# A change to a kernel

A Trainium2 kernel in raw Bass. Each change is traced through the code before it is run; then its result is given, and at the end why.

## The inputs

From the reference program:

~~~python
kernel_name = 'mk_gnn_resnorm_d4_gnn_r8_a627c1'
~~~

The reference program's inputs, by name, type and shape:

~~~text
x: float32 [6250, 48]
src: int32 [206250]
dst: int32 [206250]
edge_attr_40: float32 [206250, 40]
edge_type_8: int32 [206250]
edge_weight: float32 [206250]
edge_weight1: float32 [206250, 1]
node_type_119: int32 [6250]
node_vec: float32 [6250]
L0_gnn_weight1: float32 [8, 48, 48]
L0_gnn_weight2: float32 [8, 48, 48]
L0_gnn_bias1: float32 [48]
L0_gnn_bias2: float32 [48]
L3_gnn_W1: float32 [48, 40]
L3_gnn_b1: float32 [48]
L3_gnn_W2: float32 [48, 48]
L3_gnn_b2: float32 [48]
L3_gnn_emb: float32 [119, 32]
L3_gnn_adaptW: float32 [32, 32]
L3_gnn_gamma: float32 [48]
L3_gnn_beta: float32 [48]
~~~

## The kernel

This version passes the check below. Parts that the changes do not touch are left out, as marked.

~~~python
from contextlib import ExitStack
import numpy as np
import concourse.bass as bass
from concourse import mybir
F32 = mybir.dt.float32
BF16 = mybir.dt.bfloat16
I32 = mybir.dt.int32
U16 = mybir.dt.uint16
ALU = mybir.AluOpType
ACT = mybir.ActivationFunctionType
AX_X = mybir.AxisListType.X
PE_ONLY = (mybir.EngineType.PE,)
DVE_ONLY = (mybir.EngineType.DVE,)
ACT_ONLY = (mybir.EngineType.Activation,)
P = 128
N_NODES, FEAT, N_EDGES = 6250, 48, 206250
RELS, ATTR, EMB = 8, 40, 32
N_BUCKETS = -(-N_NODES // P)
SLOTS = N_BUCKETS + 1
# ... lines 20 to 22 left out
TILES_IN = -(-N_EDGES // P)
GROUP = 8
GROUPS = -(-(TILES_IN + N_BUCKETS) // GROUP)
TILES = GROUPS * GROUP
QUAD = 4
QUADS_IN = TILES_IN // QUAD
QUADS = TILES // QUAD
assert QUADS_IN * QUAD == TILES_IN
BANK = 512
ACC_W = 50
PER_BANK = BANK // ACC_W
ACC_BANKS = SLOTS // PER_BANK
assert ACC_BANKS * PER_BANK == SLOTS
REC = 52
R_CW, R_LO, R_DST = FEAT, FEAT + 1, FEAT + 2
META = 4
M_LO, M_IDX, M_SRC, M_NORM = range(META)
X3_MJ, X3_EMB = FEAT, FEAT + 1
X3_W = FEAT + 1 + EMB
RING = 4
RECS = 8
SPAN = 2
CHUNK = 2
CHUNKS = SLOTS // CHUNK
PAIRS = RELS // 2
CUTOFF, LN_EPS = 6.0, 1e-5
# ... lines 49 to 55 stand in the diff
            return ctx.enter_context(nc.sbuf_tensor(name, shape, dt))
        def sem(name):
            return ctx.enter_context(nc.semaphore(name))
        def dram(name, shape, dt=F32):
            return nc.dram_tensor(name, shape, dt, kind="Internal").ap()
# ... lines 61 to 63 left out
        x3_table = dram("x3_table", (NODES, X3_W))
        emb_table = dram("emb_table", (P, 2 * EMB))
        by_dst = dram("by_dst", (TILES * P, META))
        by_src = dram("by_src", (TILES * P, REC))
        ident = sb("ident", [P, P])
        before = sb("before", [P, P])
        upto = sb("upto", [P, P])
        iota = sb("iota", [P, SPAN * P])
        iota_b = sb("iota_b", [P, SPAN * P], BF16)
        ones = sb("ones", [P, P])
        zeros_b = sb("zeros_b", [P, BANK], BF16)
        default = sb("default", [P, GROUP * REC])
# ... lines 76 to 80 left out
        b2r = sb("b2r", [P, FEAT])
        embT = sb("embT", [EMB, P])
        adaptT = sb("adaptT", [EMB, EMB])
        emb_rows = sb("emb_rows", [P, 2 * EMB])
        rw1 = sb("rw1", [FEAT, PAIRS, 2 * FEAT])
# ... lines 86 to 91 stand in the diff
        zeros_c = sb("zeros_c", [P, 1])
        halfpi = sb("halfpi", [P, 1])
        big = sb("big", [P, 4 * TILES_IN])
        src_i = big[:, 0:TILES_IN].bitcast(I32)
        dst_i = sb("dst_i", [P, TILES_IN], I32)
        until_sorted = sb("until_sorted", [P, 2 * TILES_IN])
        cw = until_sorted[:, 0:TILES_IN]
        lo_src = until_sorted[:, TILES_IN:2 * TILES_IN]
        embs = until_sorted[:, 0:SLOTS * 2 * EMB].rearrange("p (b w) -> p b w", w=2 * EMB)
        row_dst = sb("row_dst", [P, TILES_IN], I32)
        row_src = sb("row_src", [P, TILES_IN], I32)
        bucket = sb("bucket", [P, TILES_IN], BF16)
        hit = big[:, TILES_IN:2 * TILES_IN].bitcast(U16).rearrange("p (s t) -> p s t", s=2)
        count = big[:, 2 * TILES_IN:3 * TILES_IN]
        scratch = big[:, 3 * TILES_IN:4 * TILES_IN]
        assert 4 * TILES_IN >= SLOTS * P
# ... lines 108 to 110 left out
        meta_b = sb("meta_b", [P, TILES, META])
        small = sb("small", [P, 8, SLOTS])
        small_i = sb("small_i", [P, SLOTS], I32)
        at_table = sb("at_table", [P, TILES], I32)
        flag = sb("flag", [P, 1], I32)
        X = sb("X", [P, SLOTS, FEAT])
        V = sb("V", [P, SLOTS, FEAT])
# ... lines 118 to 121 left out
        dinv = sb("dinv", [P, SLOTS])
        seg_max = sb("seg_max", [P, SLOTS])
        ring = sb("ring", [P, RING, GROUP, X3_W])
        ex = sb("ex", [P, 2, QUAD, SPAN * P])
# ... lines 126 to 129 left out
        W = sb("W", [P, 2, QUAD, SPAN * P])
        W_g = W[:, :, :, :].rearrange("p s j (h n) -> p s (j h) n", n=P)
        hot = row_dst[:, 0:QUAD * SPAN * P].bitcast(BF16).rearrange("p (s j n) -> p s j n", s=2, j=QUAD)
        hot_lo = sb("hot_lo", [P, 2, QUAD, P], BF16)
# ... lines 134 to 139 left out
        bt = free[:, TILES:2 * TILES]
        tens = free[:, 2 * TILES:3 * TILES]
        bt_i = free[:, 3 * TILES:4 * TILES].bitcast(I32)
        red = sb("red", [P, 2, QUAD, SPAN])
        hi_hot = sb("hi_hot", [P, 2, QUAD, SLOTS], BF16)
        ps = ctx.enter_context(nc.psum_tensor("ps", [P, 8 * BANK], F32))
        def bank(i, n=BANK, parts=P, at=0):
            return ps[0:parts, i * BANK + at:i * BANK + at + n]
# ... lines 148 to 164 left out
        s_dve = sem("s_dve")
        s_cosarg = sem("s_cosarg")
        s_cos = sem("s_cos")
# ... lines 168 to 181 left out
        s_gat = [sem(f"s_gat{i}") for i in range(RING)]
        s_w = sem("s_w")
        s_used = sem("s_used")
# ... lines 185 to 195 left out
        s_degh = sem("s_degh")
        s_deg = sem("s_deg")
        s_mask = sem("s_mask")
        s_mval = sem("s_mval")
        s_mT = sem("s_mT")
        s_red = sem("s_red")
        s_maxd = sem("s_maxd")
        s_diag = sem("s_diag")
        s_bc = sem("s_bc")
        s_bcc = sem("s_bcc")
# ... lines 206 to 212 stand in the diff
        s_ei = sem("s_ei")
        s_eir = sem("s_eir")
        s_out = sem("s_out")
        block = ctx.enter_context(nc.Block())
# ... lines 217 to 232 stand in the diff
        wgt_2 = big[:, 2320:2320 + 2 * GROUP].rearrange("p (s j) -> p s j", s=2)
# ... lines 234 to 240 stand in the diff
        def _(sp):
            def const(dst, src):
                sp.dma_start(dst, src).then_inc(s_const, 16)
                n_const[0] += 16
            sp.dma_start(dst_i[:, :], A["dst"]).then_inc(s_edges, 16)
            sp.dma_start(count_i, A["etype"]).then_inc(s_edges, 16)
            sp.dma_start(src_i, A["src"]).then_inc(s_edges, 16)
            sp.dma_start(scratch, A["norm"]).then_inc(s_edges, 16)
            sp.dma_start(cw, A["dist"]).then_inc(s_edges, 16)
            const(ident[:, :], A["const"][0])
            const(before[:, :], A["const"][1])
            const(upto[:, :], A["const"][2])
            for h in range(SPAN):
                const(iota[:, h * P:(h + 1) * P], A["const"][3 + h])
            const(first[:, :], A["const"][3 + SPAN])
# ... lines 256 to 272 left out
            sp.wait_ge(s_set, 1)
# ... lines 274 to 276 left out
            sp.dma_start(node_z[:, :], A["node_z"]).then_inc(s_node, 16)
            sp.dma_start(node_mj[:, :], A["node_mj"]).then_inc(s_node, 16)
            for c in range(CHUNKS):
                if c >= 2:
                    sp.wait_ge(s_h1p, c - 1)
                sp.dma_start(xT[:, c % 2, :], A["xT"][:, c * CHUNK * P:(c + 1) * CHUNK * P]) \
                    .then_inc(s_xT[c % 2], 16)
                if c >= 1:
                    for n in range((c - 1) * CHUNK, c * CHUNK):
                        sp.wait_ge(s_h2, n + 1)
                        sp.dma_start(h2_table[n * P * RELS:(n + 1) * P * RELS, :].rearrange("(p r) w -> p (r w)", r=RELS),
                                     h2[:, n % 2, :]).then_inc(s_h2w[n % 2], 16)
            for n in range((CHUNKS - 1) * CHUNK, SLOTS):
                sp.wait_ge(s_h2, n + 1)
                sp.dma_start(h2_table[n * P * RELS:(n + 1) * P * RELS, :].rearrange("(p r) w -> p (r w)", r=RELS),
                             h2[:, n % 2, :]).then_inc(s_h2w[n % 2], 16)
            sp.wait_ge(s_embs, 1)
            sp.dma_start(emb_table, emb_rows[:, :]).then_inc(s_embw, 16)
            dv = by_src.rearrange("(g p j) w -> p g (j w)", p=P, j=GROUP)
            sp.dma_start(dv, default[:, None, :].to_broadcast([P, GROUPS, GROUP * REC])).then_inc(s_init, 16)
            sp.wait_ge(s_plan[1], 1)
            sp.dma_start(X[:, :, :], A["x"]).then_inc(s_node, 16)
            for c in range(-(-QUADS_IN // 2)):
                n = min(2, QUADS_IN - 2 * c)
                if c >= 2:
                    sp.wait_ge(s_sp, 2 * (c - 1))
                sp.dma_start(attr[:, c % 2, 0:n * QUAD * P], A["attrT"][:, 2 * c * QUAD * P:(2 * c + n) * QUAD * P]) \
                    .then_inc(s_attr[c % 2], 16)
            sp.wait_ge(s_tab, 1)
            sp.dma_start(table_v(x1_table), X[:, :, :]).then_inc(s_tabw, 16)
            for i in range(RECS):
                sp.wait_ge(s_sc[i], 16 * QUAD * len(range(i, QUADS_IN, RECS)))
            for j in range(GROUP):
                sp.dma_start(meta_a[:, :, :].rearrange("p (g j) w -> p g j w", j=GROUP)[:, :, j, :],
                             by_src_v[:, :, j, FEAT:REC]).then_inc(s_m2, 16)
            for i in range(2):
                sp.wait_ge(s_tab, 2 + i)
                sp.dma_start(table_v(y_table[i]), V[:, :, :]).then_inc(s_tabw, 16)
            sp.wait_ge(s_tab, 4)
# ... lines 316 to 324 stand in the diff
            sp.dma_start(A["out"][full * P:N_NODES, :], X[0:N_NODES - full * P, full, :]).then_inc(s_out, 16)
            sp.wait_ge(s_out, 32)
        @block.gpsimd
        def _(pool):
            meta_b_i = meta_b[:, :, :].bitcast(I32)
            meta_a_i = meta_a[:, :, :].bitcast(I32)
            pool.wait_ge(s_flag, 1)
            halves = (slice(0, GROUPS // 2), slice(GROUPS // 2, GROUPS))
            with pool.If(pool.value_load(flag[0:1, 0:1], min_val=0, max_val=1)):
                for h in halves:
                    pool.dma_start(by_dst_v[:, h, :], default_meta[:, None, :].to_broadcast([P, GROUPS // 2, GROUP * META])) \
# ... lines 336 to 338 left out
                for t in range(TILES_IN):
                    pool.indirect_dma_start(by_dst, bass.IndirectOffsetOnAxis(ap=row_dst[:, t:t + 1], axis=0),
                                            meta_b[:, t, :], None).then_inc(s_s1, 16)
# ... lines 342 to 347 left out
            def gather(k, table, width, index):
                for g in range(GROUPS):
                    gg = k * GROUPS + g
                    if gg >= RING:
                        pool.wait_ge(s_used, 2 * (gg - RING + 1))
                    for j in range(GROUP):
                        pool.indirect_dma_start(ring[:, gg % RING, j, 0:width], None, table,
                                                bass.IndirectOffsetOnAxis(ap=index(g * GROUP + j), axis=0)) \
                            .then_inc(s_gat[gg % RING], 16)
            for i in range(2):
                pool.wait_ge(s_h2w[i], 16 * SLOTS // 2)
# ... lines 359 to 361 left out
            for q in range(QUADS_IN):
                pool.wait_ge(s_rec, q + 1)
                for j in range(QUAD):
                    t = q * QUAD + j
                    pool.indirect_dma_start(by_src, bass.IndirectOffsetOnAxis(ap=row_src[:, t:t + 1], axis=0),
# ... lines 367 to 369 left out
            pool.wait_ge(s_small, QUADS_IN)
            pool.wait_ge(s_degh, QUADS_IN)
            for b in range(SLOTS):
                pool.indirect_dma_start(embs[:, b, :], None, emb_table,
                                        bass.IndirectOffsetOnAxis(ap=node_z[:, b:b + 1], axis=0)).then_inc(s_embg, 16)
# ... lines 375 to 377 left out
            by_s = lambda t: meta_a_i[:, t, R_DST - FEAT:R_DST - FEAT + 1]
            pool.wait_ge(s_tabw, 32)
            gather(2, y_table[0], FEAT, by_s)
            pool.wait_ge(s_tabw, 48)
            gather(3, y_table[1], FEAT, by_s)
# ... lines 383 to 389 stand in the diff
        @block.tensor
        def _(pe):
            pe.wait_ge(s_const, n_const[0])
            pe.wait_ge(s_set, 4)
            pe.matmul(bank(7, EMB), embT[:, :], adaptT[:, :], start=True, stop=True).then_inc(s_embp, 1)
            pe.transpose(bank(7, EMB, at=64), embT[:, :], ident[0:EMB, 0:EMB]).then_inc(s_embp, 1)
            pe.wait_ge(s_b0in, 1)
            for i in range(4):
                mm = pe.matmul(bank(i, ICH), first[:, :], count[:, i * ICH:(i + 1) * ICH], start=True, stop=True)
            mm.then_inc(s_b0, 1)
            def relation_chunk(c):
# ... lines 401 to 403 left out
                for q in range(PAIRS):
                    mm = pe.matmul(bank(5 + q // 2, CHUNK * P, 2 * FEAT, (q % 2) * CHUNK * P), rw1[:, q, :],
                                   xT[:, c % 2, :], start=True, stop=True)
                mm.then_inc(s_h1p, 1)
                pe.wait_ge(s_h1, 2 * (c + 1))
                for i in range(CHUNK):
# ... lines 410 to 414 left out
                    for q in range(PAIRS):
                        mm = pe.matmul(bank(7 if n % 2 else 4, 2 * FEAT, P, q * 2 * FEAT), h1[:, q, i * P:(i + 1) * P],
                                       rw2[:, q, :], start=True, stop=True)
                    mm.then_inc(s_h2p, 1)
# ... lines 419 to 421 left out
            pe.matmul(bank(3, 1), ones[:, :], small[:, 6, 0:1], start=True, stop=True).then_inc(s_flagp, 1)
            def plan_sums(o):
                pe.wait_ge(s_tot[o], 1)
                tot = small[:, 0, 0:N_BUCKETS]
                pe.matmul(bank(5, N_BUCKETS), before[:, :], tot, start=True, stop=True)
                pe.matmul(bank(5, N_BUCKETS, at=64), ones[:, :], tot, start=True, stop=True)
                pe.matmul(bank(5, 1, N_BUCKETS, at=128), tot, ones[:, 0:1], start=True, stop=True).then_inc(s_pre[o], 1)
                pe.wait_ge(s_nt[o], 1)
                pe.matmul(bank(5, 1, N_BUCKETS, at=130), upto[0:N_BUCKETS, 0:N_BUCKETS], small[0:N_BUCKETS, 4, 0:1],
                          start=True, stop=True).then_inc(s_end[o], 1)
                for i in range(4):
                    pe.wait_ge(s_cmp[o], i + 1)
                    pe.matmul(bank(6, TCH), ones[0:N_BUCKETS, :], started[:, i * TCH:(i + 1) * TCH],
                              start=True, stop=True).then_inc(s_bt[o], 1)
            pe.wait_ge(s_flag, 1)
            with pe.If(pe.value_load(flag[0:1, 0:1], min_val=0, max_val=1)):
                plan_sums(0)
            pe.wait_ge(s_order, 1)
            def zero_acc():
# ... lines 441 to 452 stand in the diff
                        for h, regs in enumerate((here, after)):
                            mm = pe.matmul(ps[:, bass.ds(regs[t], width)], W[:, i, j, h * P:(h + 1) * P],
# ... lines 455 to 473 stand in the diff
            zero_acc()
            for g in range(GROUPS):
# ... lines 476 to 483 stand in the diff
                    c = q // 2
                    if q % 2 == 0:
                        pe.wait_ge(s_attr[c % 2], 16 * (c // 2 + 1))
                    if q >= 2:
                        pe.wait_ge(s_s, q - 1)
                    pe.matmul(bank(5 + q % 2, QUAD * P, FEAT), w1T[:, :],
# ... lines 490 to 492 left out
                if 0 <= r < QUADS_IN:
                    pe.wait_ge(s_s, r + 1)
                    if r >= 2:
                        pe.wait_ge(s_rec, r - 1)
                    for j in range(QUAD):
# ... lines 498 to 518 stand in the diff
                sum_quads(1, g, FEAT + 1)
            for k in (2, 3):
# ... lines 521 to 549 stand in the diff
            act.wait_ge(s_set, 4)
            for c in range(CHUNKS):
                act.wait_ge(s_h1p, c + 1)
                if c >= 1:
                    act.wait_ge(s_h2p, CHUNK * c)
                for i in range(2):
# ... lines 556 to 563 stand in the diff
                ap = ap[:, :, :] if name == "exp" else ap
# ... lines 565 to 571 stand in the diff
                    act.wait_ge(s_sp, q + 1)
                    if q >= 2:
                        act.wait_ge(s_gp, q - 1)
                    act.activation(sT[:, q % 2, :], bank(5 + q % 2, QUAD * P, FEAT), ACT.Silu,
                                   bias=b1c[:, 0:1]).then_inc(s_s, 1)
                    if q >= RECS:
                        act.wait_ge(s_sc[q % RECS], 16 * QUAD * (q // RECS))
                    ts = slice(q * QUAD, (q + 1) * QUAD)
# ... lines 580 to 608 stand in the diff
            serve()
            serve()
            for g in range(GROUPS):
                for i in range(2):
                    act.wait_ge(s_ohp, 2 * g + i + 1)
                    act.activation(oh_T[:, g % 2, 4 * i:4 * i + 4, :],
                                   bank(5 + i).rearrange("p (j n) -> p j n", j=4), ACT.Copy).then_inc(s_ohT, 1)
            serve()
            serve()
        @block.vector
        def _(dve):
            chain = [0]
            def link(ins):
                chain[0] += 1
                ins.then_inc(s_dve, 1)
                dve.wait_ge(s_dve, chain[0])
# ... lines 625 to 630 left out
            dve.tensor_copy(iota_b[:, :], iota[:, :]).then_inc(s_set, 1)
# ... lines 632 to 634 left out
            dve.tensor_copy(emb_rows[:, EMB:2 * EMB], bank(7, EMB)).then_inc(s_embs, 1)
# ... lines 636 to 646 left out
            for i in range(4):
                ts = slice(i * ICH, (i + 1) * ICH)
                dve.tensor_copy(bt[:, ts], bank(i, ICH))
                last = dve.scalar_tensor_tensor(meta_b[:, ts, M_LO], bank(i, ICH), -float(P), dst_i[:, ts],
                                                ALU.mult, ALU.add)
            link(last)
            link(dve.memset(bt[:, TILES_IN:TILES], float(N_BUCKETS - 1)))
            def columns(row, after, link):
                link(dve.tensor_scalar(bt_i, bt, float(after), 205.0, ALU.add, ALU.mult))
                link(dve.tensor_scalar(bt_i, bt_i, 11, None, ALU.logical_shift_right))
                link(dve.tensor_copy(tens, bt_i))
                link(dve.tensor_scalar(tens, tens, float(BANK - PER_BANK * ACC_W), float(after * ACC_W),
                                       ALU.mult, ALU.add))
                r = slice(row, row + 1)
                link(dve.scalar_tensor_tensor(at_table[r, :], bt[r, :], float(ACC_W), tens[r, :], ALU.mult, ALU.add))
# ... lines 662 to 669 stand in the diff
            link(dve.tensor_scalar(small[:, 6, 1:2], small[:, 6, 1:2], 0.0, None, ALU.is_lt))
            dve.tensor_tensor(small[:, 6, 0:1], small[:, 6, 0:1], small[:, 6, 1:2], ALU.add).then_inc(s_flagin, 1)
            for n in range(SLOTS):
                if n == 1:
                    dst_columns(link)
# ... lines 675 to 677 left out
                dve.tensor_copy(h2[:, n % 2, :], bank(7 if n % 2 else 4, RELS * FEAT)).then_inc(s_h2, 1)
            dve.wait_ge(s_flagp, 1)
            dve.tensor_scalar(flag[:, :], bank(3, 1), 0.5, None, ALU.is_gt).then_inc(s_flag, 1)
            def split(key, lo_out, link):
                link(dve.tensor_scalar(scratch_i, key, P.bit_length() - 1, None, ALU.logical_shift_right))
                yield
                link(dve.tensor_copy(bucket[:, :], scratch_i))
# ... lines 685 to 689 left out
            def totals(o, link):
# ... lines 691 to 694 left out
                dve.tensor_copy(small[:, 1, 0:N_BUCKETS], small[:, 0, 0:N_BUCKETS]).then_inc(s_tot[o], 1)
            def tables(o, link):
# ... lines 697 to 710 left out
                dve.tensor_copy(small[0:N_BUCKETS, 4, 0:1], one).then_inc(s_nt[o], 1)
# ... lines 712 to 723 left out
            def ranks(o, rows, link):
# ... lines 725 to 742 left out
                dve.tensor_tensor(rows, scratch_i, count_i, ALU.bitwise_or).then_inc(s_plan[o], 1)
                dve.wait_ge(s_plan[o], 1)
            def cutoff(link):
# ... lines 746 to 763 left out
                dve.tensor_tensor(cw, cw, count, ALU.min).then_inc(s_cosarg, 1)
                yield
                dve.wait_ge(s_cos, 1)
# ... lines 767 to 785 left out
            def asked():
                ask[0] += 1
                dve.wait_ge(s_sr, ask[0])
            def bc(ap):
                return ap[:, :, None].to_broadcast([P, SLOTS, FEAT])
            def layernorm(out, last=None):
# ... lines 792 to 798 left out
                dve.tensor_scalar(mean, mean, 1.0 / FEAT, LN_EPS, ALU.mult, ALU.add).then_inc(s_sq, 1)
# ... lines 800 to 806 left out
            def weights(k):
                for g in range(GROUPS):
                    gg = k * GROUPS + g
                    dve.wait_ge(s_used, 2 * (gg - 1))
                    for j in range(GROUP):
                        last = dve.tensor_scalar(W_g[:, gg % 2, j, :], iota[:, 0:P],
                                                 meta_a[:, g * GROUP + j, R_LO - FEAT:R_LO - FEAT + 1], None,
                                                 ALU.is_equal)
                    last.then_inc(s_w, 2)
            dve.wait_ge(s_order, 1)
            dve.tensor_copy(red[:, 0, 0:1, 0], zeros_c[:, 0:1]).then_inc(s_epi, 1)
            early = [split(src_i, lo_src, link), cutoff(link), totals(1, link)]
            late = [ranks(1, row_src[:, :], link)]
            def steps(queue, n):
                while queue and n > 0:
                    try:
                        next(queue[0])
# ... lines 824 to 829 stand in the diff
                    if q >= 2:
                        dve.wait_ge(s_used, q - 1)
                    for j in range(QUAD):
                        t = q * QUAD + j
# ... lines 834 to 839 stand in the diff
                    steps(early, 1000)
# ... lines 841 to 857 stand in the diff
                last = dve.tensor_tensor(banks(V)[:, k], acc[:, k, :, 0:FEAT],
                                         rb2[:, None, :].to_broadcast([P, PER_BANK, FEAT]), ALU.add)
            last.then_inc(s_epi, 1)
            dve.wait_ge(s_epi, 2)
            link(dve.scalar_tensor_tensor(V[:, :, :], V[:, :, :], 0.0, X[:, :, :], ALU.max, ALU.add))
# ... lines 863 to 883 stand in the diff
                    dve.wait_ge(s_small, r + 1)
# ... lines 885 to 907 stand in the diff
                for j in range(QUAD):
                    last = dve.tensor_scalar(hot[:, q % 2, j, :], iota_b[:, :],
                                             meta_b[:, q * QUAD + j, M_LO:M_LO + 1], None, ALU.is_equal)
                link(last)
                dve.wait_ge(s_ex, q + 1)
                dve.scalar_tensor_tensor(W[:, q % 2, :, :], ex[:, q % 2, :, :], 1.0, hot[:, q % 2, :, :],
                                         ALU.min, ALU.mult).then_inc(s_w, 1)
            dve.wait_ge(s_used, 4 * GROUPS)
            link(dve.tensor_scalar(small[:, 5, :].rearrange("p (k s) -> p k s", k=ACC_BANKS), acc[:, :, :, FEAT],
                                   1e-30, None, ALU.max))
            link(dve.reciprocal(small[:, 5, :], small[:, 5, :]))
            for k in range(ACC_BANKS):
                inv = small[:, 5, k * PER_BANK:(k + 1) * PER_BANK]
                last = dve.tensor_tensor(banks(V)[:, k], acc[:, k, :, 0:FEAT],
                                         inv[:, :, None].to_broadcast([P, PER_BANK, FEAT]), ALU.mult)
            last.then_inc(s_epi, 1)
            dve.wait_ge(s_epi, 3)
            dve.tensor_scalar(Q[:, :, :], V[:, :, :], 0.0, None, ALU.min).then_inc(s_sq, 1)
# ... lines 926 to 930 left out
            dve.tensor_tensor(V[:, :, :], X[:, :, :], bc(dinv[:, :]), ALU.mult).then_inc(s_tab, 1)
            dve.wait_ge(s_m2, 16 * GROUP)
            for k in (2, 3):
                weights(k)
                dve.wait_ge(s_used, 2 * (k + 1) * GROUPS)
                dve.wait_ge(s_tabw, 16 * k)
                dve.wait_ge(s_tab, k)
                for i in range(ACC_BANKS):
                    last = dve.tensor_tensor(banks(V)[:, i], acc[:, i, :, 0:FEAT], banks(V)[:, i], ALU.add)
                last.then_inc(s_epi, 1)
                dve.wait_ge(s_epi, k + 2)
                link(dve.tensor_tensor(V[:, :, :], V[:, :, :], bc(dinv[:, :]), ALU.mult))
                if k == 2:
                    dve.tensor_tensor(V[:, :, :], V[:, :, :], bc(dinv[:, :]), ALU.mult).then_inc(s_tab, 1)
            link(dve.tensor_tensor(V[:, :, :], V[:, :, :], X[:, :, :], ALU.add))
            layernorm(X[:, :, :])
            dve.wait_ge(s_embg, 16 * SLOTS)
            for k in range(ACC_BANKS):
                last = dve.tensor_copy(emb_of_v[:, k, :, 0:EMB], embs[:, k * PER_BANK:(k + 1) * PER_BANK, 0:EMB])
            link(last)
# ... lines 951 to 979 stand in the diff
                dve.tensor_tensor(m, m, wgt[:, :, None].to_broadcast(full), ALU.mult).then_inc(s_w, 2)
            dve.wait_ge(s_used, 10 * GROUPS)
            link(dve.tensor_scalar(small[:, 5, :].rearrange("p (k s) -> p k s", k=ACC_BANKS), acc[:, :, :, FEAT],
                                   1e-8, None, ALU.max))
            link(dve.reciprocal(small[:, 5, :], small[:, 5, :]))
            for k in range(ACC_BANKS):
                inv = small[:, 5, k * PER_BANK:(k + 1) * PER_BANK]
                last = dve.tensor_tensor(banks(V)[:, k], acc[:, k, :, 0:FEAT],
                                         inv[:, :, None].to_broadcast([P, PER_BANK, FEAT]), ALU.mult)
            link(last)
            link(dve.tensor_tensor(V[:, :, :], V[:, :, :], X[:, :, :], ALU.add))
            layernorm(V[:, :, :])
            row = [P, SLOTS, FEAT]
            link(dve.tensor_tensor(V[:, :, :], V[:, :, :], gamma[:, None, :].to_broadcast(row), ALU.mult))
            link(dve.tensor_tensor(V[:, :, :], V[:, :, :], beta[:, None, :].to_broadcast(row), ALU.add))
            link(dve.tensor_tensor(V[:, :, :], V[:, :, :], X[:, :, :], ALU.add))
            layernorm(X[:, :, :])
            dve.tensor_copy(red[:, 0, 0:1, 0], zeros_c[:, 0:1]).then_inc(s_tab, 1)
def kernel(**inputs):
# ... lines 999 to 1020 left out
    arrays = {
# ... lines 1022 to 1032 left out
        "const": np.stack([np.eye(P, dtype=f), (i[:, None] < i[None, :]).astype(f),
                           (i[:, None] <= i[None, :]).astype(f)]
                          + [np.tile((h * P + i).astype(f), (P, 1)) for h in range(SPAN)]
                          + [np.tile((i == 0).astype(f)[:, None], (1, P))]),
        "tile_no": np.tile(np.arange(TILES, dtype=f), (N_BUCKETS, 1)),
        "default": default_rec.reshape(P, GROUP * REC),
        "default_meta": np.tile(np.array([-1, 0, 0, 0], f), (P, GROUP)),
# ... lines 1040 to 1048 left out
~~~

## The check

Each version is built for the chip and then run in the instruction-level simulator with its race detector on. The run must end, and the outputs must be finite and agree with the reference within bounds. A version can fail by a data race, a semaphore race, a deadlock, NaN or inf, wrong values, a read of memory that it has not written, or a refusal by the build. The simulator fills memory that was never written with NaN and refuses most reads of bytes that still belong to an earlier tile.

## Change 1, to the kernel above

~~~diff
--- before.py
+++ after.py
@@ -49,7 +49,7 @@
 NEG = -float(2.0 ** 126)
 TCH = TILES // 4
 ICH = TILES_IN // 4
-AT_DST, AT_SRC, AT_NEXT, AT_MAX = 0, 32, 64, 96
+AT_DST, AT_SRC, AT_NEXT, AT_BUCKET = 0, 32, 64, 96
 def build(nc, A):
     with ExitStack() as ctx:
         def sb(name, shape, dt=F32):
@@ -86,6 +86,7 @@
         rw2 = sb("rw2", [2 * FEAT, PAIRS, 2 * FEAT])
         rb1 = sb("rb1", [2 * FEAT, 1])
         rb2 = sb("rb2", [P, FEAT])
+        seg_run = sb("seg_run", [P, SLOTS])
         order_mark = sb("order_mark", [P, 1])
         gamma = sb("gamma", [P, FEAT])
         beta = sb("beta", [P, FEAT])
@@ -206,7 +207,8 @@
         s_ex = sem("s_ex")
         s_sq = sem("s_sq")
         s_sr = sem("s_sr")
-        s_recl = [sem(f"s_recl{i}") for i in range(2)]
+        s_recl = [sem(f"s_recl{i}") for i in range(3)]
+        s_dinv = sem("s_dinv")
         s_oh = sem("s_oh")
         s_ohp = sem("s_ohp")
         s_ohT = sem("s_ohT")
@@ -217,16 +219,17 @@
         n_const = [0]
         asks = []
         PLAN_AT = GROUPS // 3
-        DEG_FROM = 4
-        def degree_quads(g):
-            return [q for q in (2 * (g - DEG_FROM), 2 * (g - DEG_FROM) + 1) if 0 <= q < QUADS_IN]
-        assert 2 * (GROUPS - DEG_FROM) >= QUADS_IN
+        COS_AT = 12
+        MAX_EARLY = GROUPS
+        assert QUADS - MAX_EARLY == QUADS // 2
         by_dst_v = by_dst.rearrange("(g p j) w -> p g (j w)", p=P, j=GROUP)
         by_src_v = by_src.rearrange("(g p j) w -> p g j w", p=P, j=GROUP)
         def table_v(t):
             return t.rearrange("(b p) w -> p b w", p=P)
         oh_T = ex[:, :, :, :].rearrange("p s j (h n) -> p s (j h) n", n=P)
-        rec_in = big[:, 0:2 * GROUP * REC].rearrange("p (s j w) -> p s j w", s=2, j=GROUP)
+        meta_f = meta_b[:, :, :].rearrange("p t w -> p (t w)")
+        W3 = meta_f[:, 0:4 * GROUP * P].rearrange("p (s j n) -> p s j n", s=4, j=GROUP)
+        rec_in = meta_f[:, 4096:4096 + 3 * GROUP * REC].rearrange("p (s j w) -> p s j w", s=3, j=GROUP)
         msg = big[:, 1024:1024 + 2 * GROUP * ACC_W].rearrange("p (s j w) -> p s j w", s=2, j=GROUP)
         prod = big[:, 2048:2048 + GROUP * EMB].rearrange("p (j w) -> p j w", j=GROUP)
         adapt = big[:, 2304:2304 + GROUP]
@@ -234,7 +237,6 @@
         emb_of = big[:, 2560:2560 + ACC_BANKS * BANK]
         emb_of_v = emb_of.rearrange("p (k c) -> p k c", c=BANK)[:, :, 0:PER_BANK * ACC_W] \
             .rearrange("p k (s w) -> p k s w", w=ACC_W)
-        seg_run = big[:, 0:SLOTS * P].rearrange("p (b n) -> p b n", n=P)[:, :, 0]
         REQ = [("sqrt", small[:, 3, :]), ("sqrt", small[:, 7, :]), ("exp", Q), ("sqrt", small[:, 3, :]),
                ("sqrt", small[:, 3, :]), ("sqrt", small[:, 3, :]), ("sqrt", small[:, 3, :])]
         @block.sync
@@ -316,9 +318,9 @@
             sp.dma_start(table_v(x3_table)[:, :, 0:FEAT], X[:, :, :]).then_inc(s_tabw, 16)
             sp.dma_start(table_v(x3_table)[:, :, FEAT:X3_W], embs[:, :, EMB - 1:2 * EMB]).then_inc(s_tabw, 16)
             for g in range(GROUPS):
-                if g >= 2:
-                    sp.wait_ge(s_eir, g - 1)
-                sp.dma_start(rec_in[:, g % 2, :, :], by_src_v[:, g, :, :]).then_inc(s_recl[g % 2], 16)
+                if g >= 3:
+                    sp.wait_ge(s_eir, g - 2)
+                sp.dma_start(rec_in[:, g % 3, :, :], by_src_v[:, g, :, :]).then_inc(s_recl[g % 3], 16)
             sp.wait_ge(s_tab, 5)
             full = N_NODES // P
             sp.dma_start(A["out"][0:full * P, :].rearrange("(b p) w -> p b w", p=P), X[:, 0:full, :]).then_inc(s_out, 16)
@@ -383,7 +385,7 @@
             pool.wait_ge(s_tabw, 80)
             gather(4, x3_table, X3_W, by_s)
         def offsets(engines, row, t0, n):
-            top = (N_BUCKETS - 1) * P if row == AT_MAX else (ACC_BANKS - 1) * BANK + (PER_BANK - 1) * ACC_W
+            top = N_BUCKETS - 1 if row == AT_BUCKET else (ACC_BANKS - 1) * BANK + (PER_BANK - 1) * ACC_W
             return nc.values_load_multi_w_load_instructions(
                 at_table[row:row + 1, t0:t0 + n], engines=engines, min_val=0, max_val=top,
                 skip_runtime_bounds_check_because="made from bucket numbers that are clamped")[1]
@@ -441,12 +443,24 @@
                 for i in range(ACC_BANKS):
                     pe.matmul(bank(i, BANK), zeros_b[:, 0:P], zeros_b[:, :], start=True, stop=False,
                               skip_group_check=True)
+            def transpose_logits(h, bank_no, lag):
+                q, u = h // 2, h % 2
+                pe.wait_ge(s_mval, q + 1)
+                if h >= lag:
+                    pe.wait_ge(s_red, h - lag + 1)
+                for j in range(2):
+                    for n in range(SPAN):
+                        mm = pe.transpose(bank(bank_no, P, at=(2 * j + n) * P),
+                                          ex[:, q % 2, 2 * u + j, n * P:(n + 1) * P], ident[:, :])
+                mm.then_inc(s_mT, 1)
             def sum_quads(k, g, width):
                 gg = k * GROUPS + g
                 here = offsets(PE_ONLY, AT_DST, g * GROUP, GROUP)
                 after = offsets(PE_ONLY, AT_NEXT, g * GROUP, GROUP)
                 pe.wait_ge(s_gat[gg % RING], 16 * GROUP * (gg // RING + 1))
                 for i in range(2):
+                    if k == 0:
+                        transpose_logits(2 * g + i, 7, 1)
                     pe.wait_ge(s_w, 2 * gg + i + 1)
                     for j in range(QUAD):
                         t = i * QUAD + j
@@ -455,19 +469,19 @@
                                            ring[:, gg % RING, t, 0:width], start=False, stop=False,
                                            skip_group_check=True)
                     mm.then_inc(s_used, 1)
-            def sum_group(k, g, width, rhs):
+            def sum_group(k, g, width, rhs, weights, slots):
                 gg = k * GROUPS + g
                 regs = offsets(PE_ONLY, AT_SRC, g * GROUP, GROUP)
                 pe.wait_ge(s_gat[gg % RING], 16 * GROUP * (gg // RING + 1))
                 pe.wait_ge(s_w, 2 * gg + 2)
                 for j in range(GROUP):
-                    mm = pe.matmul(ps[:, bass.ds(regs[j], width)], W_g[:, gg % 2, j, :], rhs(gg, j),
+                    mm = pe.matmul(ps[:, bass.ds(regs[j], width)], weights[:, gg % slots, j, :], rhs(gg, j),
                                    start=False, stop=False, skip_group_check=True)
                 mm.then_inc(s_used, 2)
             def degree(q):
                 pe.wait_ge(s_degh, q + 1)
                 for j in range(QUAD):
-                    mm = pe.matmul(bank(7, SLOTS), hot_lo[:, q % 2, j, :], hi_hot[:, q % 2, j, :],
+                    mm = pe.matmul(bank(2, SLOTS), hot_lo[:, q % 2, j, :], hi_hot[:, q % 2, j, :],
                                    start=(q == 0 and j == 0), stop=(q == QUADS_IN - 1 and j == QUAD - 1))
                 mm.then_inc(s_deg, 1)
             pe.wait_ge(s_epi, 1)
@@ -476,8 +490,6 @@
                 sum_quads(0, g, FEAT)
                 if g == PLAN_AT:
                     plan_sums(1)
-                for q in degree_quads(g):
-                    degree(q)
             pe.wait_ge(s_epi, 2)
             for q in range(QUADS + 1):
                 if q < QUADS_IN:
@@ -498,21 +510,15 @@
                         mm = pe.matmul(bank(7 if r % 2 else 4, FEAT, at=j * FEAT), sT[:, r % 2, j * P:(j + 1) * P],
                                        w2T[:, :], start=True, stop=True)
                     mm.then_inc(s_gp, 1)
-                if r >= 0:
-                    pe.wait_ge(s_mval, r + 1)
-                    if r >= 2:
-                        pe.wait_ge(s_red, r - 1)
-                    for j in range(QUAD):
-                        for h in range(SPAN):
-                            mm = pe.transpose(bank(2 * (r % 2) + j // 2, P, at=(2 * (j % 2) + h) * P),
-                                              ex[:, r % 2, j, h * P:(h + 1) * P], ident[:, :])
-                    mm.then_inc(s_mT, 1)
+                    degree(r)
+                if q < QUADS:
+                    transpose_logits(2 * MAX_EARLY + q, q % 2, 1 if q == 0 else 2)
             for b in range(SLOTS):
                 pe.wait_ge(s_diag, b + 1)
                 if b >= 2:
                     pe.wait_ge(s_bcc, b - 1)
                 pe.matmul(bank(5 + b % 2, P), ones[:, :], W[:, b % 2, 0, 0:P], start=True, stop=True).then_inc(s_bc, 1)
-            pe.wait_ge(s_red, QUADS)
+            pe.wait_ge(s_dinv, 1)
             pe.wait_ge(s_rec, QUADS_IN)
             zero_acc()
             for g in range(GROUPS):
@@ -521,29 +527,30 @@
                 pe.wait_ge(s_epi, k + 1)
                 zero_acc()
                 for g in range(GROUPS):
-                    sum_group(k, g, FEAT, lambda gg, j: ring[:, gg % RING, j, 0:FEAT])
+                    sum_group(k, g, FEAT, lambda gg, j: ring[:, gg % RING, j, 0:FEAT], W_g, 2)
             pe.wait_ge(s_epi, 5)
             zero_acc()
-            for g in range(GROUPS + 1):
-                if g < GROUPS:
-                    gg = 4 * GROUPS + g
-                    pe.wait_ge(s_oh, g + 1)
-                    if g >= 1:
-                        pe.wait_ge(s_ohT, 2 * g)
+            for g in range(-1, GROUPS + 1):
+                n = g + 1
+                if n < GROUPS:
+                    pe.wait_ge(s_oh, n + 1)
+                    if n >= 1:
+                        pe.wait_ge(s_ohT, 2 * n)
                     for j in range(GROUP):
-                        mm = pe.transpose(bank(5 + j // 4, P, at=(j % 4) * P), W_g[:, gg % 2, j, :], ident[:, :])
+                        mm = pe.transpose(bank(5 + j // 4, P, at=(j % 4) * P), W3[:, n % 4, j, :], ident[:, :])
                         if j % 4 == 3:
                             mm.then_inc(s_ohp, 1)
+                if 0 <= g < GROUPS:
                     eregs = offsets(PE_ONLY, AT_SRC, g * GROUP, GROUP)
                     pe.wait_ge(s_ohT, 2 * g + 2)
-                    if g >= 1:
-                        pe.wait_ge(s_eir, g)
+                    if g >= 2:
+                        pe.wait_ge(s_eir, g - 1)
                     for j in range(GROUP):
-                        mm = pe.matmul(bank(7, EMB, at=j * EMB), oh_T[:, g % 2, j, :], emb_of[:, bass.ds(eregs[j], EMB)],
-                                       start=True, stop=True)
+                        mm = pe.matmul(bank(7, EMB, at=((g % 2) * GROUP + j) * EMB), oh_T[:, g % 2, j, :],
+                                       emb_of[:, bass.ds(eregs[j], EMB)], start=True, stop=True)
                     mm.then_inc(s_ei, 1)
                 if g >= 1:
-                    sum_group(4, g - 1, FEAT + 1, lambda gg, j: msg[:, gg % 2, j, 0:FEAT + 1])
+                    sum_group(4, g - 1, FEAT + 1, lambda gg, j: msg[:, gg % 2, j, 0:FEAT + 1], W3, 4)
         @block.scalar
         def _(act):
             act.wait_ge(s_const, n_const[0])
@@ -556,8 +563,6 @@
                     act.activation(h1[:, 2 * i:2 * i + 2, :],
                                    bank(5 + i, 2 * CHUNK * P, 2 * FEAT).rearrange("p (q n) -> p q n", q=2),
                                    ACT.Relu, bias=rb1[:, 0:1]).then_inc(s_h1, 1)
-            act.wait_ge(s_cosarg, 1)
-            act.activation(cw, cw, ACT.Sin, bias=halfpi[:, 0:1], scale=-float(np.pi) / CUTOFF).then_inc(s_cos, 1)
             served = [0]
             def serve():
                 name, ap = REQ[served[0]]
@@ -565,7 +570,21 @@
                 served[0] += 1
                 act.wait_ge(s_sq, served[0])
                 act.activation(ap, ap, ACT.Exp if name == "exp" else ACT.Sqrt, bias=zeros_c[:, 0:1]).then_inc(s_sr, 1)
-            serve()
+            def masked_logits(q):
+                act.wait_ge(s_mask, q + 1)
+                if q >= 2:
+                    act.wait_ge(s_mT, 2 * (q - 1))
+                for j in range(QUAD):
+                    t = q * QUAD + j
+                    a = act.activation(ex[:, q % 2, j, :], hot[:, q % 2, j, :], ACT.Identity,
+                                       bias=meta_b[:, t, M_NORM:M_NORM + 1])
+                a.then_inc(s_mval, 1)
+            for q in range(COS_AT):
+                masked_logits(q)
+            act.wait_ge(s_cosarg, 1)
+            act.activation(cw, cw, ACT.Sin, bias=halfpi[:, 0:1], scale=-float(np.pi) / CUTOFF).then_inc(s_cos, 1)
+            for q in range(COS_AT, MAX_EARLY):
+                masked_logits(q)
             serve()
             for q in range(QUADS):
                 if q < QUADS_IN:
@@ -580,29 +599,24 @@
                     act.activation(rec[:, q % RECS, :, R_CW:R_LO + 1].rearrange("p j w -> p w j"),
                                    until_sorted[:, :].rearrange("p (w t) -> p w t", w=2)[:, :, ts], ACT.Copy)
                     act.activation(rec_i[:, q % RECS, :, R_DST], dst_i[:, ts], ACT.Copy).then_inc(s_small, 1)
-                act.wait_ge(s_mask, q + 1)
-                if q >= 2:
-                    act.wait_ge(s_mT, q - 1)
-                for j in range(QUAD):
-                    t = q * QUAD + j
-                    a = act.activation(ex[:, q % 2, j, :], hot[:, q % 2, j, :], ACT.Identity,
-                                       bias=meta_b[:, t, M_NORM:M_NORM + 1])
-                a.then_inc(s_mval, 1)
+                if q % 2 == 0:
+                    masked_logits(MAX_EARLY + q // 2)
             act.wait_ge(s_maxd, 1)
             for b in range(SLOTS):
                 if b >= 2:
                     act.wait_ge(s_bc, b - 1)
                 act.activation(W[:, b % 2, 0, 0:P], ident[:, :], ACT.Copy, scale=seg_max[:, b:b + 1]).then_inc(s_diag, 1)
+            serve()
             act.wait_ge(s_bcc, SLOTS)
             for g in range(GROUPS):
-                regs = offsets(ACT_ONLY, AT_MAX, g * GROUP, GROUP)
+                regs = offsets(ACT_ONLY, AT_BUCKET, g * GROUP, GROUP)
                 for i in range(2):
                     q = 2 * g + i
                     if q >= 2:
                         act.wait_ge(s_w, 2 * GROUPS + q - 1)
                     for j in range(QUAD):
                         t = q * QUAD + j
-                        a = act.activation(ex[:, i, j, :], big[:, bass.ds(regs[i * QUAD + j], SPAN * P)], ACT.Exp,
+                        a = act.activation(ex[:, i, j, :], big[:, bass.ds(regs[i * QUAD + j] * P, SPAN * P)], ACT.Exp,
                                            scale=-1.0, bias=meta_b[:, t, M_NORM:M_NORM + 1])
                     a.then_inc(s_ex, 1)
             serve()
@@ -662,8 +676,8 @@
             def dst_columns(link):
                 columns(AT_DST, 0, link)
                 columns(AT_NEXT, 1, link)
-                r = slice(AT_MAX, AT_MAX + 1)
-                link(dve.tensor_scalar(at_table[r, :], bt[r, :], float(P), None, ALU.mult))
+                r = slice(AT_BUCKET, AT_BUCKET + 1)
+                link(dve.tensor_copy(at_table[r, :], bt[r, :]))
             link(dve.tensor_reduce(small[:, 6, 0:1], meta_b[:, real, M_LO], AX_X, ALU.max))
             link(dve.tensor_reduce(small[:, 6, 1:2], meta_b[:, real, M_LO], AX_X, ALU.min))
             link(dve.tensor_scalar(small[:, 6, 0:1], small[:, 6, 0:1], float(SPAN * P), None, ALU.is_ge))
@@ -824,6 +838,27 @@
                         n -= 1
                     except StopIteration:
                         queue.pop(0)
+            def mask(q):
+                if q >= 2:
+                    dve.wait_ge(s_mval, q - 1)
+                for j in range(QUAD):
+                    last = dve.tensor_scalar(hot[:, q % 2, j, :], iota_b[:, :],
+                                             meta_b[:, q * QUAD + j, M_LO:M_LO + 1], NEG, ALU.not_equal, ALU.mult)
+                last.then_inc(s_mask, 1)
+            regs_of = {}
+            def take_maxima(h, bank_no):
+                q, u = h // 2, h % 2
+                if u == 0:
+                    regs_of[0] = offsets(DVE_ONLY, AT_BUCKET, q * QUAD, QUAD)
+                dve.wait_ge(s_mT, h + 1)
+                dve.tensor_reduce(red[:, h % 2, 0:2, :], bank(bank_no).rearrange("p (j h n) -> p j h n", j=2, h=SPAN),
+                                  AX_X, ALU.max).then_inc(s_red, 1)
+                dve.wait_ge(s_red, h + 1)
+                for j in range(2):
+                    at = seg_run[:, bass.ds(regs_of[0][2 * u + j], SPAN)]
+                    link(dve.tensor_tensor(at, at, red[:, h % 2, j, :], ALU.max))
+            link(dve.memset(seg_run[:, :], NEG))
+            mask(0)
             for g in range(GROUPS):
                 for i in range(2):
                     q = 2 * g + i
@@ -834,6 +869,10 @@
                         last = dve.tensor_scalar(W[:, i, j, :], iota[:, :], meta_b[:, t, M_LO:M_LO + 1],
                                                  meta_b[:, t, M_NORM:M_NORM + 1], ALU.is_equal, ALU.mult)
                     last.then_inc(s_w, 1)
+                    if i == 0:
+                        mask(g + 1)
+                    if q >= 1:
+                        take_maxima(q - 1, 7)
                 if g < PLAN_AT:
                     steps(early, 4 if g == 0 else 1)
                 elif g == PLAN_AT:
@@ -841,17 +880,8 @@
                     tables(1, link)
                 else:
                     steps(late, 2 if g % 4 == 0 else 1)
-                for q in degree_quads(g):
-                    if q >= 2:
-                        dve.wait_ge(s_deg, q - 1)
-                    for j in range(QUAD):
-                        t = q * QUAD + j
-                        dve.tensor_scalar(hot_lo[:, q % 2, j, :], iota_b[:, 0:P], lo_src[:, t:t + 1], None, ALU.is_equal)
-                    dve.tensor_tensor(hi_hot[:, q % 2, :, :],
-                                      bucket[:, q * QUAD:(q + 1) * QUAD][:, :, None].to_broadcast([P, QUAD, SLOTS]),
-                                      iota_b[:, None, 0:SLOTS].to_broadcast([P, QUAD, SLOTS]),
-                                      ALU.is_equal).then_inc(s_degh, 1)
             steps(late, 1000)
+            take_maxima(2 * GROUPS - 1, 7)
             dve.wait_ge(s_used, 2 * GROUPS)
             dve.wait_ge(s_node, 48)
             for k in range(ACC_BANKS):
@@ -863,21 +893,20 @@
             layernorm(X[:, :, :])
             dve.tensor_copy(red[:, 0, 0:1, 0], zeros_c[:, 0:1]).then_inc(s_tab, 1)
             dve.memset(ring[:, :, :, FEAT], 1.0)
-            dve.wait_ge(s_deg, QUADS_IN)
-            dve.tensor_scalar(small[:, 7, :], bank(7, SLOTS), 1.0, None, ALU.add).then_inc(s_sq, 1)
-            asked()
-            link(dve.reciprocal(dinv[:, :], small[:, 7, :]))
             link(dve.memset(rec[:, :, :, REC - 1], 0.0))
-            link(dve.memset(big[:, 0:SLOTS * P], NEG))
             for q in range(QUADS + 2):
-                if q < QUADS:
+                if q % 2 == 0 and MAX_EARLY + q // 2 + 1 < QUADS:
+                    mask(MAX_EARLY + q // 2 + 1)
+                if q < QUADS_IN:
                     if q >= 2:
-                        dve.wait_ge(s_mval, q - 1)
+                        dve.wait_ge(s_deg, q - 1)
                     for j in range(QUAD):
                         t = q * QUAD + j
-                        last = dve.tensor_scalar(hot[:, q % 2, j, :], iota_b[:, :], meta_b[:, t, M_LO:M_LO + 1], NEG,
-                                                 ALU.not_equal, ALU.mult)
-                    last.then_inc(s_mask, 1)
+                        dve.tensor_scalar(hot_lo[:, q % 2, j, :], iota_b[:, 0:P], lo_src[:, t:t + 1], None, ALU.is_equal)
+                    dve.tensor_tensor(hi_hot[:, q % 2, :, :],
+                                      bucket[:, q * QUAD:(q + 1) * QUAD][:, :, None].to_broadcast([P, QUAD, SLOTS]),
+                                      iota_b[:, None, 0:SLOTS].to_broadcast([P, QUAD, SLOTS]),
+                                      ALU.is_equal).then_inc(s_degh, 1)
                 r = q - 2
                 if 0 <= r < QUADS_IN:
                     dve.wait_ge(s_gp, r + 1)
@@ -885,23 +914,17 @@
                     dve.tensor_tensor(rec[:, r % RECS, :, 0:FEAT],
                                       bank(7 if r % 2 else 4, QUAD * FEAT).rearrange("p (j w) -> p j w", j=QUAD),
                                       b2r[:, None, :].to_broadcast([P, QUAD, FEAT]), ALU.add).then_inc(s_rec, 1)
-                if r >= 0:
-                    if r % 2 == 0:
-                        regs = offsets(DVE_ONLY, AT_MAX, r * QUAD, GROUP)
-                    dve.wait_ge(s_mT, r + 1)
-                    dve.tensor_reduce(red[:, r % 2, :, :],
-                                      ps[:, 2 * (r % 2) * BANK:(2 * (r % 2) + 2) * BANK]
-                                      .rearrange("p (j h n) -> p j h n", j=QUAD, h=SPAN), AX_X, ALU.max).then_inc(s_red, 1)
-                    dve.wait_ge(s_red, r + 1)
-                    for j in range(QUAD):
-                        at = big[:, bass.ds(regs[(r % 2) * QUAD + j], SPAN * P)] \
-                            .rearrange("p (h n) -> p h n", h=SPAN)[:, :, 0]
-                        link(dve.tensor_tensor(at, at, red[:, r % 2, j, :], ALU.max))
-            link(dve.tensor_scalar(small[:, 6, :], seg_run, NEG / 2, None, ALU.is_gt))
-            dve.tensor_tensor(seg_max[:, :], seg_run, small[:, 6, :], ALU.mult).then_inc(s_maxd, 1)
+                if 0 <= q - 1 < QUADS:
+                    take_maxima(2 * MAX_EARLY + q - 1, (q - 1) % 2)
+            link(dve.tensor_scalar(small[:, 6, :], seg_run[:, :], NEG / 2, None, ALU.is_gt))
+            dve.tensor_tensor(seg_max[:, :], seg_run[:, :], small[:, 6, :], ALU.mult).then_inc(s_maxd, 1)
             for b in range(SLOTS):
                 dve.wait_ge(s_bc, b + 1)
                 dve.tensor_copy(big[:, b * P:(b + 1) * P], bank(5 + b % 2, P)).then_inc(s_bcc, 1)
+            dve.wait_ge(s_deg, QUADS_IN)
+            dve.tensor_scalar(small[:, 7, :], bank(2, SLOTS), 1.0, None, ALU.add).then_inc(s_sq, 1)
+            asked()
+            dve.reciprocal(dinv[:, :], small[:, 7, :]).then_inc(s_dinv, 1)
             for q in range(QUADS):
                 qq = QUADS + q
                 dve.wait_ge(s_used, qq - 1)
@@ -951,29 +974,33 @@
             dve.tensor_copy(embs[:, :, EMB - 1], node_mj[:, :]).then_inc(s_tab, 1)
             def one_hots(g):
                 gg = 4 * GROUPS + g
-                dve.wait_ge(s_recl[g % 2], 16 * (g // 2 + 1))
-                dve.wait_ge(s_used, 2 * (gg - 1))
+                dve.wait_ge(s_recl[g % 3], 16 * (g // 3 + 1))
+                dve.wait_ge(s_used, 2 * (gg - 3))
                 for j in range(GROUP):
-                    last = dve.tensor_scalar(W_g[:, gg % 2, j, :], iota[:, 0:P], rec_in[:, g % 2, j, R_LO:R_LO + 1], None,
+                    last = dve.tensor_scalar(W3[:, gg % 4, j, :], iota[:, 0:P], rec_in[:, g % 3, j, R_LO:R_LO + 1], None,
                                              ALU.is_equal)
                 last.then_inc(s_oh, 1)
             one_hots(0)
+            one_hots(1)
             for g in range(GROUPS):
                 gg = 4 * GROUPS + g
-                if g + 1 < GROUPS:
-                    one_hots(g + 1)
+                if g + 2 < GROUPS:
+                    one_hots(g + 2)
+                else:
+                    dve.wait_ge(s_used, 2 * (gg - 1))
                 dve.wait_ge(s_gat[gg % RING], 16 * GROUP * (gg // RING + 1))
                 rows = ring[:, gg % RING, :, :]
+                rin = rec_in[:, g % 3, :, :]
                 wgt = wgt_2[:, g % 2, :]
                 dve.wait_ge(s_ei, g + 1)
-                dve.tensor_tensor(wgt, rec_in[:, g % 2, :, R_CW], rows[:, :, X3_MJ], ALU.mult)
+                dve.tensor_tensor(wgt, rin[:, :, R_CW], rows[:, :, X3_MJ], ALU.mult)
                 dve.tensor_copy(msg[:, gg % 2, :, FEAT], rows[:, :, X3_MJ])
-                link(dve.tensor_tensor(prod, bank(7, GROUP * EMB).rearrange("p (j w) -> p j w", j=GROUP),
-                                       rows[:, :, X3_EMB:X3_W], ALU.mult))
+                link(dve.tensor_tensor(prod, bank(7, GROUP * EMB, at=(g % 2) * GROUP * EMB)
+                                       .rearrange("p (j w) -> p j w", j=GROUP), rows[:, :, X3_EMB:X3_W], ALU.mult))
                 link(dve.tensor_reduce(adapt, prod, AX_X, ALU.add))
                 m = msg[:, gg % 2, :, 0:FEAT]
                 full = [P, GROUP, FEAT]
-                dve.tensor_tensor(m, rec_in[:, g % 2, :, 0:FEAT], adapt[:, :, None].to_broadcast(full), ALU.add) \
+                dve.tensor_tensor(m, rin[:, :, 0:FEAT], adapt[:, :, None].to_broadcast(full), ALU.add) \
                     .then_inc(s_eir, 1)
                 dve.wait_ge(s_eir, g + 1)
                 link(dve.tensor_tensor(m, m, rows[:, :, 0:FEAT], ALU.mult))
~~~

### Trace

1. Diff in order.
 - AT_MAX becomes AT_BUCKET (row 96). `seg_run` becomes its own [P, 50] tile. `s_recl` grows to 3 and `s_dinv` is new.
 - `degree_quads` goes; COS_AT and MAX_EARLY arrive.
 - `W3` and a three-slot `rec_in` are laid over `meta_b`.
 - SP's record loads go from 2 slots to 3.
 - PE: `transpose_logits` into bank 7 during k=0 and banks 0/1 later; `degree` moves to bank 2 and to the second loop; the k=4 loop is skewed by one, with bank 7 split in halves.
 - ACT: `masked_logits` runs partly in k=0, around the cosine; the second `serve()` moves after the diagonal loop; exp offsets become `regs*P`.
 - DVE: `mask` and `take_maxima`; one-hots run two groups ahead; the degree read-out comes after the broadcast.

2. Constants. TILES_IN = 1612, N_BUCKETS = 49, SLOTS = 50, GROUPS = 208, TILES = 1664, QUADS = 416, QUADS_IN = 403. The assert `QUADS - MAX_EARLY == QUADS // 2` gives 208 == 208.

3. Does the overlay fit? `meta_f` has 1664*4 = 6656 columns. `W3` takes 0..4095 and `rec_in` takes 4096..5343, so it fits. Is `meta_b` still live? `gather(4, ..., by_s)` indexes `meta_a_i`. The last `M_LO`/`M_NORM` readers belong to k=1. SP loads records after `sp.wait_ge(s_tab, 4)`, and DVE raises that after its k=3 wait on `s_used`, so the old readers are finished.

4. AT_BUCKET offsets. `tensor_copy(at_table[r, :], bt[r, :])` stores 0..48. `seg_run[ds(reg, 2)]` ends at 50 at most, and `big[ds(reg*128, 256)]` ends at 6400 of 6448. `seg_run` is memset to NEG under `link` before its first read. Every access is in range.

5. k=0 loop, first trips. DVE issues mask(0), W for quad 0, mask(1), W for quad 1, then `take_maxima(0, 7)`, which waits s_mT 1. PE's transpose h=0 needs s_mval 1, which ACT supplies from s_mask 1. PE's h=1 needs s_red 1, given by that reduce. At g=1, mask(2) waits s_mval 1, and ACT's quad 2 waits s_mT 2 (h=0 and 1, the readers of ex slot 0). With lag 1, bank 7 is never written while DVE reads it. The last trip issues mask(208); `take_maxima(415, 7)` follows the loop. This closes by counting.

6. The cosine inside that loop. ACT does quads 0..11 and then waits `s_cosarg`. DVE can run until `take_maxima(24)` at g=12, so `cosarg` must come within 4 + 11 = 15 steps of `early`. The step that waits `s_cos` must not come before g=10, because quad 11 needs mask(11). The yields of `split` and `cutoff` are partly in left-out lines, so this window cannot be checked.

7. Second loop. At q=0, PE's h=416 goes to bank 0 with lag 1 and waits s_red 416, which is the last early reduce. At q=1, h=417 goes to bank 1 and also waits s_red 416. At q=2, h=418 waits s_red 417, so bank 0 has been read. ACT's quad 208 comes at q=0 with s_mask 209 already given. DVE's mask(210) at q=2 waits s_mval 209. `degree(0)` runs on PE at q=1, and DVE's q=2 waits s_deg 1. The last trip has mask(415) at q=412, ACT's quad 415 at q=414 and h=831 read at q=416. Banks 0/1, 2, 4/7 and 5/6 stay apart, and no cycle appears.

8. Degree read-out. Is bank 2 zeroed before DVE reads it? `pe.wait_ge(s_dinv, 1)` stands before `zero_acc()`, and `s_dinv` rises on the reciprocal that follows the read. The lost `link` on `dinv` is covered because DVE later waits for `s_used` counts that PE raises after `s_dinv`. ACT's second `serve()` follows the diagonals, which do not depend on it.

9. k=4 rings. 832 % 4 = 0, so `gg % 4` equals `n % 4`. `one_hots(g + 2)` waits s_used 2*(gg-1), meaning group gg-2 is summed. That frees the W3 slot and also `msg[gg % 2]`; the `else` branch keeps that wait for the last two groups. The record load for g+2 needs s_eir g, raised in trip g-1. `oh_T` slot 0 is rewritten for group 2 after s_ohp 5, whose transposes follow group 0's product on PE; matmuls complete in program order. These rings hold.

10. k=4 bank 7. The old wait was `if g >= 1: pe.wait_ge(s_eir, g)`: the previous group had to be read before any new write. Now it is `if g >= 2: pe.wait_ge(s_eir, g - 1)`, with the output at `((g % 2) * GROUP + j) * EMB`. Columns 0..255 serve even groups and 256..511 odd ones, all in one 2 KiB bank. The bytes are disjoint, but the bank and all four quadrants are shared.

11. Does another line order PE's product g=1 after DVE's `prod` read of group 0?
 - DVE trip 0: `one_hots(2)` raises s_oh to 3, then s_gat, `dve.wait_ge(s_ei, 1)`, then the read of bank 7 columns 0..255.
 - PE trip g=1: n=2 waits s_oh 3 (before the DVE read) and s_ohT 4 (ACT's copies of group 1), transposes into banks 5/6, waits s_ohT 4 again, and writes bank 7 columns 256..511. For g=1 there is no s_eir wait.
 - `sum_group(4, 0, ...)`, which would wait for DVE's s_w, comes after that product.
 Nothing orders the two.

12. Middle trip, g=100: PE waits s_eir 99, so groups 0..98 are read. Group 99's read needs only s_ei 100, which PE gave one trip earlier. `sum_group` on the preceding trip was for group 98. The read of group 99 and the write of group 100 remain unordered; the pattern recurs to g=207.

13. The Trainium skill's PSUM page states that two engines on the same bank and quadrant at once collide even on disjoint columns, that the hardware does not arbitrate, and that guarding must be by bank and quadrant rather than address. Double buffering inside bank 7 breaks that. Elsewhere the code alternates whole banks (4/7, 0/1, 5/6).

14. Weighing. The bank 7 conflict between PE's product for group g+1 and DVE's `prod` read of group g is open on every k=4 trip up to the last product. The unseen step count around COS_AT is a lesser risk of deadlock, with no printed line showing one. The forecast is a race reported on PSUM bank 7 in the last phase; doubt remains over whether disjoint columns are counted.

Verdict before the run: it fails with a data race (chance of passing: 33 in 100).

### Result

The version failed with a data race.

~~~text
PsumBankConflict: PSUM bank conflict (core 0): DVE READ(ps) and the earlier PE WRITE(ps) both use PSUM bank 7, partitions 0-31, and nothing orders them: the earlier instruction is PE instruction #17367 and engine DVE is only synchronized with PE instructions through #17353.
Prior Instruction I-121817 :  PE Matmult out=[dt.float32@ps_set+4000:[[4096, 128], [1, 32]]] in=[dt.float32@big_set:R[PE_tmp_121815][[6448, 128], [1, 32]], dt.float32@ex_set+1664:[[2048, 128], [1, 128]]] start_tensor_calc=True stop_tensor_calc=True tile_size=(128, 128) tile_position=(0, 0) 
Current Instruction I-205685 : DVE TensorTensor out=[dt.float32@big_set+2048:[[6448, 128], [1, 256]]] in=[dt.float32@ps_set+3584:[[4096, 128], [1, 256]], dt.float32@ring_set+49:[[2592, 128], [81, 8], [1, 32]]] op=AluOpType.mult  update:S[s_dve]++1
~~~

## Trying a fix

Steps 10 to 12 found this fault. PE's `ps_set+4000` is column 416 of bank 7, the odd half with j=5; DVE's `ps_set+3584` is the even half. PE must wait for s_eir g before product g, because banks 0-4 accumulate and 5-6 hold transposes, leaving none spare.

~~~diff
--- before.py
+++ after.py
@@ -544,6 +544,6 @@
                     eregs = offsets(PE_ONLY, AT_SRC, g * GROUP, GROUP)
                     pe.wait_ge(s_ohT, 2 * g + 2)
-                    if g >= 2:
-                        pe.wait_ge(s_eir, g - 1)
+                    if g >= 1:
+                        pe.wait_ge(s_eir, g)
                     for j in range(GROUP):
                         mm = pe.matmul(bank(7, EMB, at=((g % 2) * GROUP + j) * EMB), oh_T[:, g % 2, j, :],
~~~

DVE raises s_eir to g only after its linked read of group g-1, so product g can no longer meet that read in bank 7. The stricter wait adds no cycle: DVE trip g-1 needs s_ei g and sums through group g-3, both issued by PE before trip g. The skew, W3 and three record slots stay. A fault later in k=4, in the overlay on meta_b or the final trips, could still appear. Chance of passing: 90 in 100.

The patched version passed the check.

The pass confirms that PE's wait for s_eir g removes the reported conflict in the simulator; the patched version was not run on a chip. The patch cures the fault. It gives up the overlap of a product with the previous group's read that the change sought in bank 7, so the two halves remain but no longer buffer. The try says that PE must wait for s_eir g, which is stricter than the rule: `.then_inc(s_eir, 1)` also covers the reduce and the add, and a wait for a signal on the `prod` multiply itself would order the bank 7 read as well.

## Why change 1 failed

The deciding rule is on the Trainium skill's PSUM page: engines are kept apart by bank and quadrant, not by address. Before the change, `if g >= 1: pe.wait_ge(s_eir, g)` protected these lines, since DVE raises `s_eir` after its read of bank 7.

On a chip. An actual overlap raises `PSUM_COLLISION` and can corrupt the read.

The trace in hindsight. The forecast was right. Steps 10 to 13 decided it, and they hold: shared bank 7, the missing wait at g=1, the recurrence at g=100, and the bank-wide rule.

The result settles the doubt left in step 14: the checker does count disjoint columns of one bank as a conflict. The other doubt, step 6's cosine window, rested on left-out yields of `split` and `cutoff`; the patched version keeps COS_AT and those loops and passes, so no deadlock arises there in the simulator. The rings that step 9 counted likewise stand unchanged in the patched version.

To carry over. When a PSUM buffer is double-buffered by splitting one bank and a wait is loosened by one trip, check whether one engine can read or write one half while another reads or writes the other: the ordering must hold per bank and quadrant, however disjoint the columns.
